# A change to a kernel

A Trainium2 kernel in raw Bass. Each change is traced through the code before it is run; then its result is given, and at the end why.

## The inputs

The reference program's inputs, by name, type and shape:

~~~text
x: float32 [32, 32, 256]
ctx_1024: float32 [32, 257, 256]
L0_xattn_Wq: float32 [256, 256]
L0_xattn_bq: float32 [256]
L0_xattn_Wk: float32 [256, 256]
L0_xattn_bk: float32 [256]
L0_xattn_Wv: float32 [256, 256]
L0_xattn_bv: float32 [256]
L0_xattn_Wo: float32 [256, 256]
L0_xattn_bo: float32 [256]
L0_attn_qkv_w: float32 [256, 768]
L0_attn_qkv_b: float32 [768]
L0_attn_rq_w: float32 [256, 64]
L0_attn_rq_b: float32 [64]
L0_attn_rkv_w: float32 [256, 128]
L0_attn_rkv_b: float32 [128]
L0_attn_rout_w: float32 [64, 256]
L0_attn_rout_b: float32 [256]
L0_attn_out_w: float32 [256, 256]
L0_attn_out_b: float32 [256]
L0_attn_gl_w: float32 [16, 1]
L0_attn_gr_w: float32 [16, 1]
L0_ffn_ln1_w: float32 [256]
L0_ffn_ln1_b: float32 [256]
L0_ffn_w_qkv: float32 [256, 768]
L0_ffn_w_proj: float32 [256, 256]
L0_ffn_ln2_w: float32 [256]
L0_ffn_ln2_b: float32 [256]
L0_ffn_gate_w: float32 [256, 8]
L0_ffn_gate_b: float32 [8]
L0_ffn_w1: float32 [8, 256, 1024]
L0_ffn_w2: float32 [8, 1024, 256]
L1_xattn_Wq: float32 [256, 256]
L1_xattn_bq: float32 [256]
L1_xattn_Wk: float32 [256, 256]
L1_xattn_bk: float32 [256]
L1_xattn_Wv: float32 [256, 256]
L1_xattn_bv: float32 [256]
L1_xattn_Wo: float32 [256, 256]
L1_xattn_bo: float32 [256]
L1_attn_Wq: float32 [256, 1024]
L1_attn_Wkv: float32 [256, 2048]
L1_attn_Wo: float32 [1024, 256]
L1_attn_bo: float32 [256]
L1_attn_rel_emb: float32 [32, 16]
L1_ffn_ln1_weight: float32 [256]
L1_ffn_ln1_bias: float32 [256]
L1_ffn_ln2_weight: float32 [256]
L1_ffn_ln2_bias: float32 [256]
L1_ffn_qkv_weight: float32 [384, 256]
L1_ffn_proj_weight: float32 [256, 256]
L1_ffn_router_weight: float32 [16, 256]
L1_ffn_moe_w1: float32 [16, 512, 256]
L1_ffn_moe_w2: float32 [16, 256, 512]
~~~

## The kernel

This version passes the check below. Parts that the changes do not touch are left out, as marked.

~~~python
import concourse.bass as bass
from concourse import mybir
from contextlib import ExitStack
F32 = mybir.dt.float32
U32 = mybir.dt.uint32
I32 = mybir.dt.int32
ALU = mybir.AluOpType
ACT = mybir.ActivationFunctionType
AX = mybir.AxisListType
P = 128
D = 256
DK = D // P
SEQS, SEQ = 32, 32
TOK = SEQS * SEQ
TILES = TOK // P
SPT = P // SEQ
CTX = 257
HEADS = 16
HD = D // HEADS
HPG = 4
GROUPS = HEADS // HPG
# ... lines 22 to 33 left out
ROWS = {n: (i * D, D) for names in (("L0x_bo", "L0a_bo", "L0f_ln2_w", "L0f_ln2_b", "L0f_gate_b"),
                                    ("L1x_bo", "L1a_bo", "L1f_ln2_w", "L1f_ln2_b")) for i, n in enumerate(names)}
# ... lines 36 to 41 left out
for _name, _n in (("ident", P), ("qmask", HPG), ("scaled_qmask", HPG), ("vmask", HPG), ("fold", SEQ), ("own_batch", SEQS * 8),
                  ("group_mask", GROUPS), ("same_head", P), ("not_first", P), ("row_not_first", 1),
                  ("mask_L0a", SEQ), ("mask_L1f", SEQ), ("before", P), ("ones", P), ("countdown", 16),
# ... lines 45 to 49 left out
    def __init__(self, eng, sem, n=0):
        self.eng, self.sem, self.n = eng, sem, n
# ... lines 52 to 55 left out
def kernel_program(nc, io, out):
    ctx = ExitStack()
    with ctx:
        def sb(name, shape, dt=F32):
            return ctx.enter_context(nc.sbuf_tensor(name, shape, dt))
# ... lines 61 to 69 left out
        xw = sb("xw", [P, 4, DK, D])
# ... lines 71 to 89 left out
        def carve(region, sizes):
            at, got = 0, []
            for n in sizes:
                got.append(region[:, at:at + n])
                at += n
            return got
        zeros = sb("zeros", [P, D])
        zeros_set = sem("zeros_set")
        zeroed = sem("zeroed")
# ... lines 99 to 105 left out
        def shared_signals():
            started = {}
            def signal(name, total):
                if name not in shared:
                    shared[name] = [sem(name), 0]
                handle, count = shared[name]
                started[id(handle)] = count
# ... lines 113 to 119 stand in the diff
                + [DK * HPG * SEQ] * 2 + [D] * 2 + [32] * 2 + [P] * 2 + [DK * SEQS, DK * P, 4 * D])
            ctxT = [t.rearrange("p (k n) -> p k n", k=DK) for t in (ctx_a, ctx_b)]
            kT = [t.rearrange("p (k n) -> p k n", k=DK) for t in (kt_a, kt_b)]
            v = [t.rearrange("p (c n) -> p c n", c=2) for t in (v_a, v_b)]
            probs = [t.rearrange("p (g n) -> p g n", g=GROUPS) for t in (p_a, p_b)]
            probsT = [t.rearrange("p (c g n) -> p c g n", c=2, g=GROUPS) for t in (pt_a, pt_b)]
# ... lines 126 to 133 left out
            wq, wk, wv, wo = (xw[:, i] for i in range(4))
            signal, since = shared_signals()
            w_loaded = signal("xattn_w_loaded", 16 * len(weights))
# ... lines 137 to 169 left out
            x_done = signal("xattn_x_done", TILES // 2)
# ... lines 171 to 178 left out
            def steps(eng, step):
                step(0, 0, first=True)
                step(1, 1)
                with eng.Fori(1, SEQS // 2 - 1) as i:
                    step(2 * i, 0)
# ... lines 184 to 193 stand in the diff
                        eng.wait_ge(v_done, since(v_done) + b - 1)
                    eng.dma_start(ctxT[par], io["ctxT"][bass.ds(b, 1)].rearrange("o p k n -> p (o k) n")) \
                       .then_inc(ctx_loaded[par], 16)
                load(0, 0, after=False)
                load(1, 1, after=False)
# ... lines 199 to 201 left out
            def pool(eng):
# ... lines 203 to 206 left out
                for k in range(DK):
                    eng.tensor_copy(last_rep[:, k], last_ctx[:, k].unsqueeze(2).broadcast_to([P, SEQS, GROUPS])) \
# ... lines 209 to 213 left out
                def build_qbd(b, par, after=True):
                    if after:
                        eng.wait_ge(scores_done, since(scores_done) + 4 * b - 4)
                    eng.tensor_tensor(
                        qbd[par],
                        qT[:, :, bass.ds(b * SEQ, SEQ)].unsqueeze(2).broadcast_to([P, DK, HPG, SEQ]),
                        const("qmask").unsqueeze(1).unsqueeze(3).broadcast_to([P, DK, HPG, SEQ]),
                        ALU.mult).then_inc(qbd_ready, 1)
                eng.wait_ge(qT_ready, since(qT_ready) + 4)
                build_qbd(0, 0, after=False)
                def step(b, par, first=False, last=False):
                    if not last:
                        build_qbd(b + 1, 1 - par, after=not first)
# ... lines 227 to 229 left out
                    eng.tensor_tensor(
                        zlast[par].rearrange("p (i g) -> p i g", g=GROUPS),
                        probs[par][:, :, CTX - 1:CTX].rearrange("p g o -> p o g").broadcast_to([P, 8, GROUPS]),
                        const("own_batch")[:, bass.ds(8 * b, 8)].unsqueeze(2).broadcast_to([P, 8, GROUPS]),
                        ALU.mult).then_inc(z_ready, 1)
                steps(eng, step)
            def pe(eng):
# ... lines 237 to 244 left out
                eng.wait_ge(w_loaded, since(w_loaded) + 64)
# ... lines 246 to 292 left out
                def step(b, par, first=False, last=False):
# ... lines 294 to 297 left out
                    if not last:
# ... lines 299 to 303 left out
                    if not last:
# ... lines 305 to 343 left out
            def act(eng):
# ... lines 345 to 360 left out
                def out_feats(b, par, first=False):
                    eng.wait_ge(collapse_done, since(collapse_done) + b + 1)
                    for m in range(DK):
                        t = eng.activation(featT[:, m, bass.ds(b * SEQ, SEQ)], bank_oT[:, m], ACT.Identity,
                                           bias=col(f"{L}_bv", m))
                    t.then_inc(oT_ready, 1)
                def step(b, par, first=False, last=False):
# ... lines 368 to 377 left out
                    if not last:
# ... lines 379 to 383 left out
            def dve(eng):
                chain = Chain(eng, chain_sem, since(chain_sem))
                x_before(eng)
# ... lines 387 to 405 left out
                eng.tensor_tensor(vlast[0:32].rearrange("p (s g n) -> p s g n", s=4, g=GROUPS),
                                  bank[0:32, 0:2, :].rearrange("p a (b g n) -> p (a b) g n", b=2, g=GROUPS),
                                  const("group_mask")[0:32].unsqueeze(1).unsqueeze(3)
                                  .broadcast_to([32, 4, GROUPS, D // GROUPS]),
                                  ALU.mult).then_inc(vlast_ready, 1)
                def build_obd(b, par):
# ... lines 412 to 415 left out
                    for g in range(GROUPS):
                        t = eng.scalar_tensor_tensor(
# ... lines 418 to 420 left out
                            const("vmask").unsqueeze(2).broadcast_to([P, HPG, HD]), ALU.mult, ALU.mult)
                    t.then_inc(obd_ready, 1)
                def step(b, par, first=False, last=False):
# ... lines 424 to 435 left out
                    for c in range(2):
# ... lines 437 to 439 left out
                        eng.tensor_copy(probsT[par][:, c], bank_pT[c]).then_inc(pT_ready, 1)
# ... lines 441 to 446 left out
                for i in range(TILES // 2):
                    eng.wait_ge(proj_done, since(proj_done) + i + 1)
                    pair = x[:, 2 * i:2 * i + 2].rearrange("p c n -> p (c n)")
                    eng.tensor_tensor(pair, bank[:, i, :], pair, ALU.add).then_inc(x_done, 1)
# ... lines 451 to 457 stand in the diff
            var_ready = signal("norm_var_ready", 1)
            rstd_ready = signal("norm_rstd_ready", 1)
            done = signal("norm_done", TILES)
            def pool(eng):
                eng.wait_ge(constants_set, 1)
                eng.wait_ge(var_ready, since(var_ready) + 1)
                eng.tensor_tensor(rstd[:], vareps[:], minus_half[:], ALU.pow).then_inc(rstd_ready, 1)
            def dve(eng):
                chain = Chain(eng, chain_sem, since(chain_sem))
                before(eng)
                for c in range(TILES):
                    t = eng.bn_stats(stats[:, c], src[:, c])
                chain.link(t)
                for c in range(TILES):
                    t = eng.bn_aggr(moments[:, c], stats[:, c])
                chain.link(t)
                eng.tensor_scalar(vareps[:], moments[:, :, 1], EPS, None, ALU.add).then_inc(var_ready, 1)
                eng.wait_ge(rstd_ready, since(rstd_ready) + 1)
# ... lines 476 to 483 stand in the diff
            NG = GROUPS + (1 if latent else 0)
            LINKS = 5 if latent else 4
            NB = NG * SPT
            (hN, hT, hT4, kT, qbd, vbd, probs, probsT, oT) = carve(
# ... lines 488 to 510 left out
            w_loaded = sem(f"{L}_w_loaded")
# ... lines 512 to 533 left out
            x_done = signal("attn_x_done", TILES)
# ... lines 535 to 558 left out
            def steps(eng, step):
# ... lines 560 to 563 left out
                step(TILES - 1, last=True)
            def sp(eng):
                load_after(eng)
# ... lines 567 to 577 stand in the diff
                    eng.wait_ge(w_loaded, 16 * len(weights))
                    for k in range(DK):
                        for i in range(2):
                            eng.tensor_copy(
                                w_qkv[:, k, (i + 1) * D:(i + 2) * D].rearrange("p (g r d) -> p g r d", g=GROUPS, r=HPG),
                                narrow[:, k, nq + i * LAT:nq + (i + 1) * LAT].rearrange("p (g d) -> p g d", g=GROUPS)
                                .unsqueeze(2).broadcast_to([P, GROUPS, HPG, HD])).then_inc(kv_spread, 1)
                        eng.tensor_copy(w_qkv[:, k, 0:D], narrow[:, k, 0:nq]).then_inc(kv_spread, 1)
                if out_bias is not None:
                    for c in range(TILES):
                        eng.tensor_tensor(dst[:, c], dst[:, c], out_bias, ALU.add).then_inc(bias_added, 1)
                if latent:
                    setup_ready(eng, L)
# ... lines 591 to 596 stand in the diff
            def pe(eng):
                def transposes(c, first=False):
                    eng.wait_ge(hN_ready, since(hN_ready) + c + 1)
# ... lines 600 to 660 left out
                def weigh(c, first=False):
# ... lines 662 to 665 left out
                    for g in range(GROUPS):
                        r = (g % 2) * LAT
                        for j in range(SPT):
                            at = block_at(g, j) * SEQ
                            t = eng.matmul(bank_oT[r:r + LAT, g // 2, j * SEQ:(j + 1) * SEQ], vbd[:, j, g],
                                           probsT[:, at:at + SEQ], start=True, stop=True)
                    if latent:
                        for j in range(SPT):
                            at = block_at(GROUPS, j) * SEQ
                            t = eng.matmul(bank_lat[:, j * SEQ:(j + 1) * SEQ], r_vbd[:, j],
                                           probsT[:, at:at + SEQ], start=True, stop=True)
                    t.then_inc(pv_done, 1)
                def remote(c, first=False):
                    eng.wait_ge(oT_ready, since(oT_ready) + c + 1)
                    if not first:
                        eng.wait_ge(x_done, since(x_done) + c)
# ... lines 682 to 691 left out
                def output(c, first=False):
                    if latent:
                        eng.wait_ge(mixT_ready, c + 1)
                    else:
                        eng.wait_ge(oT_ready, since(oT_ready) + c + 1)
                        if not first:
                            eng.wait_ge(x_done, since(x_done) + c)
# ... lines 699 to 701 left out
                def step(c, first=False, second=False, last=False):
# ... lines 703 to 705 left out
                    if not last:
# ... lines 707 to 717 left out
                eng.wait_ge(w_loaded, 16 * len(weights))
# ... lines 719 to 809 left out
            def dve(eng):
                def softmax(c, first=False):
# ... lines 812 to 837 left out
                    eng.transpose(probsT, probs).then_inc(pT_ready, 1)
# ... lines 839 to 873 left out
                def add_output(c):
                    eng.wait_ge(out_done, since(out_done) + c + 1)
                    to = dst[:, bass.ds(c, 1)].rearrange("p o n -> p (o n)")
                    eng.tensor_tensor(to, bank_out, to, ALU.add).then_inc(x_done, 1)
# ... lines 878 to 896 left out
            def x_after(eng):
                eng.wait_ge(x_done, since(x_done) + TILES)
            return dict(sp=sp, pool=pool, pe=pe, act=act, dve=dve), x_after
        def experts_top1(L, tok, normed, wb, gate_w, gate_b, before):
            scr_in, scr_out = io["scratch_in0"], io["scratch_out0"]
            E, HID, NBLK = 8, 1024, TILES + 8 - 1
# ... lines 903 to 908 left out
            def small(name, shape, dt=F32):
                return sb(f"{L}_{name}", [P] + shape, dt)
# ... lines 911 to 921 left out
            owner = small("owner", [NBLK], I32)
# ... lines 923 to 943 left out
            x_done = sem(f"{L}_x_done")
# ... lines 945 to 948 left out
            def steps(eng, step):
# ... lines 950 to 952 left out
                step(NBLK - 1, last=True)
            def sp(eng):
                eng.dma_start(gw[:], gate_w).then_inc(gate_loaded, 16)
                def load(b, wait=True):
                    if wait:
                        eng.wait_ge(inT_done, b)
                    eng.dma_start(block_in, scr_in[bass.ds(b * P, P), :]).then_inc(in_loaded, 16)
# ... lines 960 to 963 left out
            def pool(eng):
                eng.wait_ge(zeroed, 32)
                for c in range(TILES):
                    eng.wait_ge(slot_ready, 1)
                    eng.indirect_dma_start(scr_in, bass.IndirectOffsetOnAxis(ap=slot[:, c:c + 1], axis=0),
                                           normed[:, c], None, bounds_check=NBLK * P - 1,
                                           oob_is_err=False).then_inc(scattered, 16)
                def keep(b):
                    eng.wait_ge(out_ready, b + 1)
                    eng.dma_start(scr_out[bass.ds(b * P, P), :], block_out).then_inc(out_kept, 16)
# ... lines 974 to 977 left out
                for c in range(TILES):
                    eng.indirect_dma_start(back[:, c], None, scr_out,
                                           bass.IndirectOffsetOnAxis(ap=slot[:, c:c + 1], axis=0),
                                           bounds_check=NBLK * P - 1, oob_is_err=False).then_inc(gathered[c // 4], 16)
            gathered = [sem(f"{L}_gathered{i}") for i in range(2)]
            def pe(eng):
# ... lines 984 to 999 left out
                eng.matmul(bank[:, 5, 0:TILES * E], const("before"), flat, start=True, stop=False,
# ... lines 1001 to 1007 left out
                def transpose_in(b, first=False):
                    eng.wait_ge(in_loaded, 16 * b + 16)
# ... lines 1010 to 1020 stand in the diff
                                           big[:, bass.ds(e * (DK * HID) + k * HID + i * 512, 512)],
                                           start=k == 0, stop=k == DK - 1)
                    t.then_inc(up_done, 1)
                def transpose_hidden(b, first=False):
                    eng.wait_ge(hid_ready, b + 1)
                    if not first:
                        eng.wait_ge(hidT_ready, b)
# ... lines 1028 to 1053 stand in the diff
                    eng.wait_ge(sT_done, i + 1)
                    eng.activation(hT[:, :, 2 * i * P:(2 * i + 2) * P].rearrange("p k (c n) -> p c k n", c=2),
                                   bank[:, i, :].rearrange("p (c k n) -> p c k n", c=2, k=DK),
# ... lines 1057 to 1068 left out
            def dve(eng):
                chain = Chain(eng, chain_sem)
                before(eng)
                chain.link(eng.tensor_tensor(normed, normed, w_norm.unsqueeze(1).broadcast_to([P, TILES, D]),
                                             ALU.mult))
                eng.tensor_tensor(normed, normed, b_norm.unsqueeze(1).broadcast_to([P, TILES, D]), ALU.add) \
# ... lines 1075 to 1077 left out
                chain.link(eng.tensor_tensor(logits[:], bank[:, 4, 0:TILES * E].rearrange("p (c e) -> p c e", e=E),
                                             gate_b.unsqueeze(1).broadcast_to([P, TILES, E]), ALU.add))
                chain.link(eng.tensor_reduce(best[:], logits[:], AX.X, ALU.max))
                chain.link(eng.tensor_tensor(onehot[:], logits[:], best[:].unsqueeze(2).broadcast_to([P, TILES, E]),
                                             ALU.is_equal))
                chain.link(eng.tensor_tensor(logits[:], onehot[:], const("countdown")[:, 8:16].unsqueeze(1)
                                             .broadcast_to([P, TILES, E]), ALU.mult))
                chain.link(eng.tensor_reduce(best[:], logits[:], AX.X, ALU.max))
                eng.tensor_tensor(onehot[:], logits[:], best[:].unsqueeze(2).broadcast_to([P, TILES, E]),
# ... lines 1087 to 1091 left out
                chain.link(eng.tensor_tensor(grid, count[:].unsqueeze(2).broadcast_to([P, E, TILES]),
                                             const("multiples").unsqueeze(1).broadcast_to([P, E, TILES]),
# ... lines 1094 to 1096 left out
                chain.link(eng.tensor_tensor(upto, n_blocks[:].unsqueeze(1).broadcast_to([P, E, E]),
# ... lines 1098 to 1100 left out
                chain.link(eng.tensor_tensor(ended, block_end[:].unsqueeze(1).broadcast_to([P, NBLK, E]),
                                             const("iota")[:, 0:NBLK].unsqueeze(2).broadcast_to([P, NBLK, E]),
                                             ALU.is_le))
                chain.link(eng.tensor_reduce(owner_f[:], ended, AX.X, ALU.add))
                eng.tensor_scalar(owner[:], owner_f[:], float(E - 1), None, ALU.min).then_inc(owner_ready, 1)
                chain.link(eng.tensor_tensor(block_end[:], block_end[:], n_blocks[:], ALU.subtract))
                chain.link(eng.tensor_scalar(block_end[:], block_end[:], float(P), None, ALU.mult))
                chain.link(eng.tensor_tensor(logits[:], bank[:, 5, 0:TILES * E].rearrange("p (c e) -> p c e", e=E),
                                             block_end[:].unsqueeze(1).broadcast_to([P, TILES, E]), ALU.add))
# ... lines 1110 to 1129 left out
                def step(b, first=False, last=False):
                    if not last:
# ... lines 1132 to 1136 left out
                for c in range(TILES):
                    if c % 4 == 0:
                        eng.wait_ge(gathered[c // 4], 16 * 4)
                    eng.tensor_tensor(x[:, c], x[:, c], back[:, c], ALU.add).then_inc(x_done, 1)
            def x_after(eng):
                eng.wait_ge(x_done, TILES)
            return dict(sp=sp, pool=pool, pe=pe, act=act, dve=dve), x_after
        def wide_attention(L, src, emb, before, load_after, banks_free):
# ... lines 1145 to 1151 left out
            probsT, rel_bias = carve(big[:, 28672:], [HEADS * P, HEADS * SEQ])
            probsT = probsT.rearrange("p (a n) -> p a n", a=HEADS)
# ... lines 1154 to 1160 left out
            w_loaded = sem(f"{L}_w_loaded")
            bias_added = sem(f"{L}_bias_added")
            blocks_cleared = sem(f"{L}_blocks_cleared")
# ... lines 1164 to 1179 left out
            x_done = sem(f"{L}_x_done")
# ... lines 1181 to 1186 left out
            def steps(eng, step):
# ... lines 1188 to 1190 left out
                step(TILES - 1, last=True)
            def sp(eng):
                load_after(eng)
                for dram, tile in ((w_rows("L1_attn_Wq"), wq), (w_rows("L1_attn_Wkv"), wkv),
                                   (io["L1_attn_Wo"].rearrange("(k p) n -> p k n", p=P), wo),
                                   (io["buckets"].rearrange("b (k n) -> b k n", k=SEQ), buckets), (emb, emb_sb[:])):
                    eng.dma_start(tile, dram).then_inc(w_loaded, 16)
            def pool(eng):
                before(eng)
                eng.memset(probsT, 0.0).then_inc(blocks_cleared, 1)
                def stage_in(c, wait=True):
# ... lines 1202 to 1207 stand in the diff
                    eng.tensor_tensor(x[:, c], x[:, c], row(f"{L}_bo"), ALU.add).then_inc(bias_added, 1)
                with eng.Fori(1, TILES) as c:
                    stage_in(c)
            def pe(eng):
                eng.wait_ge(w_loaded, 80)
# ... lines 1213 to 1250 left out
                def weigh(c, first=False):
# ... lines 1252 to 1255 left out
                    for h in range(HEADS):
                        r = (h % 2) * WHD
                        t = eng.matmul(bank_oT[r:r + WHD, h // 2], v_w[:, h * WHD:(h + 1) * WHD],
                                       probsT[:, (h % 2) * 8 + h // 2], start=True, stop=True)
                    t.then_inc(pv_done, 1)
                def output(c, first=False):
                    eng.wait_ge(oT_ready, c + 1)
                    if not first:
                        eng.wait_ge(x_done, c)
# ... lines 1265 to 1288 left out
            def act(eng):
# ... lines 1290 to 1315 left out
                def step(c, first=False, last=False):
                    if not last:
# ... lines 1318 to 1320 left out
                    if not last:
# ... lines 1322 to 1326 left out
            def dve(eng):
                before(eng)
# ... lines 1329 to 1334 left out
                def softmax(c, first=False):
# ... lines 1336 to 1348 left out
                    eng.tensor_tensor(s3, s3, row_max[:].unsqueeze(2).broadcast_to([P, HEADS, SEQ]), ALU.subtract) \
# ... lines 1350 to 1353 left out
                    link(eng.tensor_tensor(s3, s3, inv_sum[:].unsqueeze(2).broadcast_to([P, HEADS, SEQ]), ALU.mult))
                    if first:
                        eng.wait_ge(blocks_cleared, 1)
                    else:
                        eng.wait_ge(pv_done, c)
                    for j in range(SPT):
                        own = slice(j * SEQ, (j + 1) * SEQ)
                        t = eng.transpose(probsT[own, :, own], s3[own])
                    t.then_inc(pT_ready, 1)
                def add_output(c):
                    eng.wait_ge(out_done, c + 1)
                    to = x[:, bass.ds(c, 1)].rearrange("p o n -> p (o n)")
                    eng.tensor_tensor(to, bank_out, to, ALU.add).then_inc(x_done, 1)
                def step(c, first=False, last=False):
                    if not first:
                        add_output(c - 1)
                    if not last:
                        softmax(c + 1)
                softmax(0, first=True)
                eng.wait_ge(bias_added, TILES)
                steps(eng, step)
                add_output(TILES - 1)
            def x_after(eng):
                eng.wait_ge(x_done, TILES)
            return dict(sp=sp, pool=pool, pe=pe, act=act, dve=dve), x_after
        def experts_top2(L, tok, normed, wb, router, before, load_after):
            scr_in, scr_out = io["scratch_in1"], io["scratch_out1"]
            E, HID, CAP, HALF = 16, 512, 160, 80
            ROWS_E = E * CAP
            KH = HID // P
# ... lines 1384 to 1390 left out
            back = [back1.rearrange("p (c n) -> p c n", c=TILES),
                    xw[:].rearrange("p i k n -> p (i k) n")]
            w_norm, b_norm = wb
            def small(name, shape, dt=F32):
                return sb(f"{L}_{name}", [P] + shape, dt)
# ... lines 1396 to 1407 left out
            w_loaded = sem(f"{L}_w_loaded")
# ... lines 1409 to 1430 left out
            x_done = sem(f"{L}_x_done")
# ... lines 1432 to 1434 left out
            def expert_rows(dram, e):
                return dram[bass.ds(e * CAP, CAP), :].rearrange("(i p) n -> p i n", p=HALF)
            def steps(eng, step):
# ... lines 1438 to 1440 left out
                step(E - 1, last=True)
            def sp_weights(eng):
                load_after(eng)
                eng.dma_start(gw[:], router).then_inc(gate_loaded, 16)
                for i, (name, k) in enumerate((("L1_ffn_w1T", DK), ("L1_ffn_w2T", KH))):
                    for e in range(0, E, 2):
                        at = i * 16384 + e * 1024
                        eng.dma_start(big[:, at:at + 2048].rearrange("p (e k n) -> p e k n", e=2, k=k),
                                      io[name][e:e + 2].rearrange("e (k p) n -> p e k n", p=P)).then_inc(w_loaded, 16)
            def sp(eng):
# ... lines 1451 to 1458 left out
            def pool(eng):
                eng.wait_ge(zeroed, 32)
                for i in range(2):
                    eng.wait_ge(slot_ready, i + 1)
                    for c in range(TILES):
                        eng.indirect_dma_start(scr_in, bass.IndirectOffsetOnAxis(ap=slot_to[i][:, c:c + 1], axis=0),
# ... lines 1465 to 1473 left out
                for c in range(TILES):
                    for i in range(2):
                        eng.indirect_dma_start(back[i][:, c], None, scr_out,
                                               bass.IndirectOffsetOnAxis(ap=slot_from[i][:, c:c + 1], axis=0),
                                               bounds_check=ROWS_E - 1,
                                               oob_is_err=False).then_inc(gathered[c // 4], 16)
            def pe(eng):
# ... lines 1481 to 1512 left out
                def up(e, first=False):
                    eng.wait_ge(inT_ready, e + 1)
                    eng.wait_ge(w_up_ready, e + 1)
                    for i in range(2):
                        if not first:
                            eng.wait_ge(hid_ready, 2 * e + i - 1)
                        for m in range(2):
                            at = (2 * i + m) * P
                            for k in range(DK):
                                t = eng.matmul(bank_up[i][:, m], w_up3[:, k, at:at + P], rows_inT[:, k],
                                               start=k == 0, stop=k == DK - 1)
                        t.then_inc(up_done, 1)
                def down(e, first=False):
                    if not first:
                        eng.wait_ge(out_ready, e)
                    for i in range(2):
                        for k in range(KH):
                            if i == 0 and k % 2 == 0:
                                eng.wait_ge(hid_ready, 2 * e + 1 + k // 2)
                            t = eng.matmul(bank_down[:, i], hidT[:, k, i * HALF:(i + 1) * HALF],
                                           big[:, bass.ds(e * (KH * D) + 16384 + k * D, D)],
                                           start=k == 0, stop=k == KH - 1)
                    t.then_inc(down_done, 1)
                def step(e, first=False, last=False):
                    if not last:
                        transpose_in(e + 1)
                    down(e, first=first)
                    if not last:
                        up(e + 1)
                eng.wait_ge(w_loaded, 16 * E)
                transpose_in(0, first=True)
                up(0, first=True)
# ... lines 1545 to 1563 left out
            def dve(eng):
                chain = Chain(eng, chain_sem)
                before(eng)
                setup_ready(eng, L)
                chain.link(eng.tensor_tensor(normed, normed, w_norm.unsqueeze(1).broadcast_to([P, TILES, D]),
                                             ALU.mult))
                eng.tensor_tensor(normed, normed, b_norm.unsqueeze(1).broadcast_to([P, TILES, D]), ALU.add) \
                   .then_inc(scaled_ready, 2)
                chain.link(eng.tensor_tensor(x[:], x[:], tok, ALU.add))
                def over_experts(v):
                    return v.unsqueeze(2).broadcast_to([P, TILES, E])
                def over_tiles(v):
                    return v.unsqueeze(1).broadcast_to([P, TILES, E])
# ... lines 1577 to 1609 left out
                def features_in(e, first=False):
                    if not first:
                        eng.wait_ge(up_done, 2 * e)
                    eng.tensor_copy(w_up, big[:, bass.ds(e * (DK * HID), DK * HID)]).then_inc(w_up_ready, 1)
# ... lines 1614 to 1620 left out
                def step(e, first=False, last=False):
                    if not last:
                        features_in(e + 1)
                    rows_back(e, first=first)
                eng.wait_ge(w_loaded, 16 * E)
                features_in(0, first=True)
                steps(eng, step)
                for c in range(TILES):
# ... lines 1629 to 1633 left out
                    eng.scalar_tensor_tensor(x[:, c], back[1][:, c], top[1][:, c:c + 1], x[:, c], ALU.mult,
                                             ALU.add).then_inc(x_done, 1)
            w_up3 = w_up.rearrange("p (k n) -> p k n", k=DK)
            def x_after(eng):
                eng.wait_ge(x_done, TILES)
            return dict(sp=sp, sp_weights=sp_weights, pool=pool, pe=pe, act=act, dve=dve), x_after
        def x_start(eng):
            eng.wait_ge(x_loaded, 16)
        layers = []
        def add(made):
            layers.append(made[0])
            return made[1]
        def w_rows(name):
# ... lines 1647 to 1653 stand in the diff
        after_L0a = add(self_attention(
            "L0a", tokA, x,
            [(w_rows("L0_attn_qkv_w"), w_qkv), (w_rows("L0_attn_out_w"), w_out), (w_rows("L0_attn_rq_w"), rq_w),
             (w_rows("L0_attn_rkv_w"), rkv_w), (io["L0_attn_rout_w"], rout_w[0:LAT])],
            w_qkv, w_out, after, mask="mask_L0a", latent=(rq_w, rkv_w, rout_w, gate_l), out_bias=row("L0a_bo")))
        experts_loaded = sem("experts_loaded")
        def load_experts(eng):
            after_L0x(eng)
            for e in range(8):
                eng.dma_start(big[:, e * 2048:(e + 1) * 2048].rearrange("p (k n) -> p k n", k=DK),
                              io["L0_ffn_w1"][e].rearrange("(k p) n -> p k n", p=P)).then_inc(experts_loaded, 16)
            for e in range(8):
# ... lines 1666 to 1668 left out
                eng.dma_start(big[:, at:at + 2048].rearrange("p (k n) -> p k n", k=8),
                              io["L0_ffn_w2"][e].rearrange("(k p) n -> p k n", p=P)).then_inc(experts_loaded, 16)
        xw_flat = xw[:].rearrange("p i k n -> p (i k n)")
        f_qkv, f_out = (t.rearrange("p (k n) -> p k n", k=DK) for t in carve(xw_flat, [DK * 3 * D, DK * D]))
        after = add(norm_tokens("L0f_norm1", x, tokA, after_L0a))
        after = add(norm_tokens("L0f_norm2", tokA, tokB, after))
        L0f = self_attention(
            "L0f", tokB, tokA, [(w_rows("L0_ffn_w_qkv"), f_qkv), (w_rows("L0_ffn_w_proj"), f_out)],
            f_qkv, f_out, after, ln=("L0f_ln1_w", "L0f_ln1_b"), bias=False, load_after=after_L0x)
        layers.append(dict(sp=L0f[0].pop("sp")))
# ... lines 1679 to 1685 stand in the diff
        def load_rows(eng):
            after_L0m(eng)
# ... lines 1688 to 1697 stand in the diff
            after_L1a(eng)
            eng.dma_start(io["scratch_x"].rearrange("(c p) n -> p c n", p=P), x[:]).then_inc(x_kept, 16)
            eng.wait_ge(x_kept, 16)
            turned = io["scratch_x"].rearrange("(i c j) n -> j i c n", j=SPT, c=TILES)
            for j in range(SPT):
                eng.dma_start(x[j * SEQ:(j + 1) * SEQ], turned[j]).then_inc(x_turned, 16)
        def after_turn(eng):
            eng.wait_ge(x_turned, 16 * SPT)
        layers.append(dict(sp=turn_x))
        after = add(norm_tokens("L1f_norm1", x, tokA, after_turn))
        after = add(norm_tokens("L1f_norm2", tokA, tokB, after))
        L1f, after = self_attention(
# ... lines 1710 to 1716 stand in the diff
                                  w_rows("L1_ffn_router_weightT"), after, after_L1a)
        layers.insert(len(layers) - 4, dict(sp=L1m.pop("sp_weights")))
        layers.append(L1m)
        block = ctx.enter_context(nc.Block())
        @block.sync
        def _(sync):
            sync.dma_start(x[:], io["x"].rearrange("(c p) d -> p c d", p=P)).then_inc(x_loaded, 16)
            sync.dma_start(consts[:], io["consts"]).then_inc(setup_loaded, 16)
            sync.dma_start(cols[:], io["cols"]).then_inc(setup_loaded, 16)
            sync.dma_start(rows[:], io["rows0"].broadcast_to([P, NROWS])).then_inc(setup_loaded, 16)
            for layer in layers:
                if "sp" in layer:
                    layer["sp"](sync)
            after(sync)
            turned = out.rearrange("(i c j) n -> j i c n", j=SPT, c=TILES)
            for j in range(SPT):
                sync.dma_start(turned[j], x[j * SEQ:(j + 1) * SEQ]).then_inc(out_stored, 16)
            sync.wait_ge(out_stored, 16 * SPT)
        @block.gpsimd
# ... lines 1736 to 1746 stand in the diff
        @block.tensor
        def _(pe):
            for layer in layers:
# ... lines 1750 to 1752 left out
        def _(act):
            for layer in layers:
# ... lines 1755 to 1757 left out
        def _(dve):
            for layer in layers:
                if "dve" in layer:
                    layer["dve"](dve)
def _shape_constants():
    import numpy as np
    p = np.arange(P)
    first, second = p % SEQ, p // SEQ
    earlier = first[:, None] < first[None]
    table = {
# ... lines 1768 to 1779 left out
        "before": p[:, None] < p[None],
# ... lines 1781 to 1801 left out
def kernel(**inputs):
# ... lines 1803 to 1840 left out
    for n in ("Wq", "Wk", "Wv", "Wo"):
        arrays["L0_xattn_" + n] = a["L0_xattn_" + n]
# ... lines 1843 to 1847 left out
    for n in ("Wq", "Wk", "Wv", "Wo"):
        arrays["L1_xattn_" + n] = a["L1_xattn_" + n].T
    for n in ("Wq", "Wkv", "Wo", "rel_emb"):
# ... lines 1851 to 1857 left out
    io = {k: nc.dram_tensor("in_" + k, v.shape, mybir.dt.from_np(v.dtype), kind="ExternalInput").ap()
          for k, v in arrays.items()}
    out = nc.dram_tensor("out", (TOK, D), F32, kind="ExternalOutput").ap()
    for name, n in (("scratch_in0", 15 * P), ("scratch_out0", 15 * P), ("scratch_in1", 20 * P),
                    ("scratch_out1", 20 * P), ("scratch_x", TOK)):
        io[name] = nc.dram_tensor(name, (n, D), F32, kind="Internal").ap()
# ... lines 1864 to 1866 left out
~~~

## The check

Each version is built for the chip and then run in the instruction-level simulator with its race detector on. The run must end, and the outputs must be finite and agree with the reference within bounds. A version can fail by a data race, a semaphore race, a deadlock, NaN or inf, wrong values, a read of memory that it has not written, or a refusal by the build. The simulator fills memory that was never written with NaN and refuses most reads of bytes that still belong to an earlier tile.

## Change 1, to the kernel above

~~~diff
--- before.py
+++ after.py
@@ -113,7 +113,7 @@
                 shared[name][1] += total
                 return handle
             return signal, lambda handle: started[id(handle)]
-        def cross_attention(L, weights, x_before):
+        def cross_attention(L, weights, x_before, weights_before):
             (ctx_a, ctx_b, kt_a, kt_b, v_a, v_b, p_a, p_b, pt_a, pt_b, qbd_a, qbd_b, o_a, o_b,
              z_a, z_b, zt_a, zt_b, last_ctx, last_rep, vlast) = carve(
                 big, [DK * CTX] * 2 + [DK * CTX] * 2 + [2 * D] * 2 + [GROUPS * CTX] * 2 + [2 * GROUPS * P] * 2
@@ -184,10 +184,12 @@
                     step(2 * i + 1, 1)
                 step(SEQS - 2, 0)
                 step(SEQS - 1, 1, last=True)
+            def sp_weights(eng):
+                weights_before(eng)
+                for i, w in enumerate(weights):
+                    eng.dma_start(xw[:, i], w.rearrange("(k p) n -> p k n", p=P)).then_inc(w_loaded, 16)
             def sp(eng):
                 x_before(eng)
-                for i, w in enumerate(weights):
-                    eng.dma_start(xw[:, i], w.rearrange("(k p) n -> p k n", p=P)).then_inc(w_loaded, 16)
                 eng.dma_start(last_ctx, io["ctx_lastT"].rearrange("(k p) s -> p k s", p=P)).then_inc(last_loaded, 16)
                 def load(b, par, after=True):
                     if after:
@@ -451,7 +453,7 @@
             featN = qT[:].rearrange("p k (c n) -> p (k c) n", n=D)
             def x_after(eng):
                 eng.wait_ge(x_done, since(x_done) + TILES // 2)
-            return dict(sp=sp, pool=pool, pe=pe, act=act, dve=dve), x_after
+            return dict(sp=sp, sp_weights=sp_weights, pool=pool, pe=pe, act=act, dve=dve), x_after
         def norm_tokens(L, src, dst, before, more=()):
             signal, since = shared_signals()
             chain_sem = signal("norm_chain", 2)
@@ -476,8 +478,8 @@
                 for c in range(TILES):
                     eng.tensor_scalar(dst[:, c], src[:, c], moments[:, c, 0:1], rstd[:, c:c + 1],
                                       ALU.subtract, ALU.mult).then_inc(done, 1)
-            def after(eng):
-                eng.wait_ge(done, since(done) + TILES)
+            def after(eng, tiles=TILES):
+                eng.wait_ge(done, since(done) + tiles)
             return dict(pool=pool, dve=dve), after
         def self_attention(L, src, dst, weights, w_qkv, w_out, before, mask=None, ln=None, bias=True,
                            latent=None, spread_kv=None, out_bias=None, load_after=lambda eng: None):
@@ -567,11 +569,11 @@
                 for dram, tile in weights:
                     eng.dma_start(tile, dram).then_inc(w_loaded, 16)
             def pool(eng):
-                before(eng)
                 def stage_in(c, wait=True):
                     if wait:
                         eng.wait_ge(nT_done, since(nT_done) + c)
                     eng.tensor_copy(hN, src[:, bass.ds(c, 1)].rearrange("p o n -> p (o n)")).then_inc(hN_ready, 1)
+                before(eng, 1)
                 stage_in(0, wait=False)
                 if spread_kv:
                     narrow, nq = spread_kv
@@ -591,6 +593,7 @@
                     for w, v in ((gate_l, "L0a_gl"), (gate_r, "L0a_gr")):
                         eng.tensor_tensor(w, const("same_head"), col(v).broadcast_to([P, P]), ALU.mult) \
                            .then_inc(gate_w_ready, 1)
+                before(eng)
                 stage_in(1)
                 with eng.Fori(2, TILES) as c:
                     stage_in(c)
@@ -1010,11 +1013,12 @@
                     for k in range(DK):
                         t = eng.transpose(bank_inT[:, k], block_in[:, k * P:(k + 1) * P], ident)
                     t.then_inc(inT_done, 1)
-                def up(b, first=False):
+                def expert(b):
+                    return eng.value_load(owner[0:1, bass.ds(b, 1)], min_val=0, max_val=E - 1)
+                def up(b, e, first=False):
                     eng.wait_ge(inT_ready, b + 1)
                     if not first:
                         eng.wait_ge(hid_ready, b)
-                    e = eng.value_load(owner[0:1, bass.ds(b, 1)], min_val=0, max_val=E - 1)
                     for i in range(2):
                         for k in range(DK):
                             t = eng.matmul(bank_up[i], block_inT[:, k],
@@ -1028,26 +1032,27 @@
                     for k in range(HID // P):
                         t = eng.transpose(bank_hT[k // 4][:, k % 4], hid[:, k * P:(k + 1) * P], ident)
                     t.then_inc(hidT_done, 1)
-                def down(b, first=False):
+                def down(b, e, first=False):
                     eng.wait_ge(hidT_ready, b + 1)
                     if not first:
                         eng.wait_ge(out_ready, b)
-                    e = eng.value_load(owner[0:1, bass.ds(b, 1)], min_val=0, max_val=E - 1)
                     for k in range(HID // P):
                         t = eng.matmul(bank_down, hidT[:, k], big[:, bass.ds(e * (HID // P * D) + 16384 + k * D, D)],
                                        start=k == 0, stop=k == HID // P - 1)
                     t.then_inc(down_done, 1)
                 def step(b, first=False, last=False):
-                    if not last:
+                    own = expert(b)
+                    if not last:
+                        following = expert(b + 1)
                         transpose_in(b + 1)
                     transpose_hidden(b, first=first)
                     if not last:
-                        up(b + 1)
-                    down(b, first=first)
+                        up(b + 1, following)
+                    down(b, own, first=first)
                 eng.wait_ge(owner_ready, 1)
                 eng.wait_ge(experts_loaded, 16 * 16)
                 transpose_in(0, first=True)
-                up(0, first=True)
+                up(0, expert(0), first=True)
                 steps(eng, step)
             def act(eng):
                 for i in range(TILES // 2):
@@ -1202,6 +1207,7 @@
                     if wait:
                         eng.wait_ge(nT_done, c)
                     eng.tensor_copy(hN, src[:, bass.ds(c, 1)].rearrange("p o n -> p (o n)")).then_inc(hN_ready, 1)
+                before(eng, 1)
                 stage_in(0, wait=False)
                 setup_ready(eng, L)
                 for c in range(TILES):
@@ -1647,7 +1653,16 @@
             return io[name].rearrange("(k p) n -> p k n", p=P)
         tokA = featT[:].rearrange("p k (c n) -> p (k c) n", n=D)
         tokB = qT[:].rearrange("p k (c n) -> p (k c) n", n=D)
-        after_L0x = add(cross_attention("L0x", [io["L0_xattn_" + w] for w in ("Wq", "Wk", "Wv", "Wo")], x_start))
+        L0x, after_L0x = cross_attention("L0x", [io["L0_xattn_" + w] for w in ("Wq", "Wk", "Wv", "Wo")], x_start,
+                                         lambda eng: None)
+        layers += [dict(sp=L0x.pop("sp_weights")), L0x]
+        def zero_scratch(eng):
+            eng.wait_ge(zeros_set, 1)
+            for name in ("scratch_in0", "scratch_in1"):
+                n = io[name].shape[0] // P
+                eng.dma_start(io[name].rearrange("(b p) n -> p b n", p=P),
+                              zeros[:].unsqueeze(1).broadcast_to([P, n, D])).then_inc(zeroed, 16)
+        layers.append(dict(pool=zero_scratch))
         after = add(norm_tokens("L0a_norm", x, tokA, after_L0x))
         w_qkv, w_out, rq_w, rkv_w, rout_w, gate_l = carve(saw, [DK * 3 * D, DK * D, DK * LAT, DK * 2 * LAT, D, P])
         w_qkv, w_out, rq_w, rkv_w = (t.rearrange("p (k n) -> p k n", k=DK) for t in (w_qkv, w_out, rq_w, rkv_w))
@@ -1679,7 +1694,9 @@
         early = len(layers)
         layers.append(dict(sp=load_experts))
         layers.append(L0f[0])
-        after = add(norm_tokens("L0f_norm3", tokA, tokB, L0f[1]))
+        after_L0f = L0f[1]
+        after = add(norm_tokens("L0f_norm3", tokA, tokB, after_L0f))
+        before_experts = len(layers)
         after = add(experts_top1("L0m", tokA, tokB, (row("L0f_ln2_w"), row("L0f_ln2_b")),
                                  w_rows("L0_ffn_gate_w"), row("L0f_gate_b"), after))
         after_L0m = after
@@ -1688,10 +1705,12 @@
             eng.dma_start(rows[:, 0:NROWS1], io["rows1"].broadcast_to([P, NROWS1])).then_inc(setup_loaded, 16)
         narrow, s_qkv, s_out = (t.rearrange("p (k n) -> p k n", k=DK) for t in
                                 carve(saw, [DK * 384, DK * 3 * D, DK * D]))
-        L1x, after_L1x = cross_attention("L1x", [io["L1_xattn_" + w] for w in ("Wq", "Wk", "Wv", "Wo")], after_L0m)
+        L1x, after_L1x = cross_attention("L1x", [io["L1_xattn_" + w] for w in ("Wq", "Wk", "Wv", "Wo")], after_L0m,
+                                         after_L0f)
         L1a_norm, after = norm_tokens("L1a_norm", x, tokA, after_L1x)
         L1a, after_L1a = wide_attention("L1a", tokA, io["L1_attn_rel_emb"], after, after_L0m, after_L1x)
-        layers += [dict(sp=load_rows), dict(sp=L1a.pop("sp")), L1x, L1a_norm, L1a]
+        layers.insert(before_experts, dict(sp=L1x.pop("sp_weights")))
+        layers += [dict(sp=load_rows), L1x, L1a_norm, L1a]
         x_kept = sem("x_kept")
         x_turned = sem("x_turned")
         def turn_x(eng):
@@ -1710,7 +1729,7 @@
             "L1f", tokB, tokA, [(w_rows("L1_ffn_qkv_weightT"), narrow), (w_rows("L1_ffn_proj_weightT"), s_out)],
             s_qkv, s_out, after, mask="mask_L1f", ln=("L1f_ln1_w", "L1f_ln1_b"), bias=False,
             spread_kv=(narrow, D), load_after=after_L0a)
-        layers.insert(early, dict(sp=L1f.pop("sp")))
+        layers.insert(early + 1, dict(sp=L1f.pop("sp")))
         layers.append(L1f)
         after = add(norm_tokens("L1f_norm3", tokA, tokB, after))
         L1m, after = experts_top2("L1m", tokA, tokB, (row("L1f_ln2_w"), row("L1f_ln2_b")),
@@ -1736,11 +1755,6 @@
         def _(pool):
             pool.memset(minus_half[:], -0.5).then_inc(constants_set, 1)
             pool.memset(zeros[:], 0.0).then_inc(zeros_set, 1)
-            pool.wait_ge(zeros_set, 1)
-            for name in ("scratch_in0", "scratch_in1"):
-                n = io[name].shape[0] // P
-                pool.dma_start(io[name].rearrange("(b p) n -> p b n", p=P),
-                               zeros[:].unsqueeze(1).broadcast_to([P, n, D])).then_inc(zeroed, 16)
             for layer in layers:
                 if "pool" in layer:
                     layer["pool"](pool)
~~~

### Trace

1. The hunks, in order.
 - `cross_attention` takes `weights_before`. The four `xw[:, i]` DMAs (semaphore `w_loaded`) move from `sp` to a new `sp_weights`, which is returned.
 - `norm_tokens`' `after` takes `tiles`; its wait is on `done`.
 - `self_attention`'s pool: the opening `before(eng)` becomes `before(eng, 1)` ahead of `stage_in(0)`. The full `before(eng)` now sits ahead of `stage_in(1)`. Touched: `src`, `hN`, `dst`, `hN_ready`, `bias_added`.
 - `experts_top1`'s pe: `value_load` of `owner` is hoisted into `step` and passed to `up` and `down`.
 - `wide_attention`'s pool gains `before(eng, 1)`.
 - The zeroing of `scratch_in0/1` becomes a pool layer after L0x (`zeros_set`, `zeroed`).
 - List edits: L1x's weight DMAs are inserted at `before_experts`, L1a's `sp` stays in its layer, and L1f's weights go in at `early + 1`.

2. L0x weights. `sp_weights` calls `lambda eng: None`, then issues 4 DMAs of +16, so 64. The tensor engine waits `since(w_loaded) + 64` = 64. Nothing earlier in the printed program writes `xw`, and the loads come from external inputs. The wait on the full 64 covers all four transfers. Closed.

3. L1x weights. Does the early load overwrite `xw` while it holds `f_qkv` and `f_out`? Those belong to L0f. The new block first runs `weights_before`, which is `after_L0f`, a wait on L0f's `attn_x_done` for all TILES outputs. Each `add_output(c)` follows `out_done`, so the projections, and through the chain the qkv matmuls, are finished. Count: L0x contributed 64, `since` for L1x is 64, and L1x waits for 128. L0x's wait at 64 cannot be met by these later increments before it should be, since the sync queue reaches them only after L0f is complete. Closed.

4. List positions. `layers.insert(before_experts, ...)` runs before `layers.insert(early + 1, ...)`, and `early` is the smaller index, so the second insertion only shifts the first. The sync queue then has `load_experts` (after L0x), L1f weights (after L0a), the L1x weights (after L0f), then the experts layer. Each wait is on work by other engines whose own loads precede it on this queue: L0f's loads are in the dictionary appended before `early`. No cycle appears.

5. The L1a weights now go out after L1x's sync program instead of before it. Their consumer waits `w_loaded` 80, and `load_after` still runs first. Delay alone results.

6. Zeroing. `zero_scratch` waits `zeros_set` 1 on the queue that issued the memset, then adds 2 × 16 = 32 to `zeroed`. Both expert layers' pool programs wait `zeroed` 32 before scattering. The layer is placed after L0x and before L0m and L1m on the pool queue. Closed.

7. Expert index. `owner_ready` is waited on before `up(0, expert(0), ...)`. In `step`, `expert(b + 1)` is skipped on the last step, so the largest index is NBLK - 1 = 14, inside `owner`'s 15. `own` is the block's own expert and `following` is the next one's, matching `down(b, own)` and `up(b + 1, following)`. The values equal those of the earlier code.

8. The narrowed wait, first use. Does `before(eng, 1)` find the parameter? The `before` given to L0a, L0f, L1f and L1a is each time the result of `norm_tokens`, whose `after(eng, tiles=TILES)` accepts it. The wait is `since(done) + 1`. Norm's loop issues c = 0 first with `.then_inc(done, 1)`, so the value 1 above the start means tile 0 is written. `stage_in(0)` reads only `src[:, 0]`. Later `stage_in(1)` and the loop from 2 to 7 come after the full `before(eng)`. The reads of `src` are covered.

9. What stands between the two waits? For L0a the call is `"L0a", tokA, x`, with `out_bias=row("L0a_bo")`, so `dst` is `x`. There `spread_kv` is None, so its wait on `w_loaded` is not run. The next lines are
 `for c in range(TILES): eng.tensor_tensor(dst[:, c], dst[:, c], out_bias, ALU.add).then_inc(bias_added, 1)`,
 which write `x[:, 0]` to `x[:, 7]`. Only afterwards comes `setup_ready` and the moved `before(eng)`.

10. Who else touches `x` then? L0a's norm is `norm_tokens("L0a_norm", x, tokA, after_L0x)`. On VectorE it runs, for c = 0 to 7, `eng.tensor_scalar(dst[:, c], src[:, c], moments[:, c, 0:1], rstd[:, c:c + 1], ...)`, where `src` is `x`. By hand: at c = 0 `done` rises to 1 above its start. GpSimd passes, copies `tokA[:, 0]` to `hN`, and adds the bias to `x[:, 0]`, which is safe because the norm's read of tile 0 is complete. Next it writes `x[:, 1]`. VectorE's read of `x[:, 1]` raises `done` to 2, and nothing on the pool queue waits for 2. The same holds for tiles 2 to 7, up to `x[:, 7]` against `done` = 8. Does another semaphore order them? `stage_in(0, wait=False)` waits on nothing, and the bias loop itself holds no wait. The Trainium skill's overview says engines run in parallel and synchronise only through semaphores, so issue order gives nothing here. The earlier code had `before(eng)`, a wait for all 8, ahead of the loop; that ordering went with the move. This is an unordered read on VectorE against a write on GpSimd of the same SBUF bytes.

11. The other callers. L0f passes `bias=False` and no `out_bias`, so the loop is absent. L1f has `spread_kv`, whose copies read `narrow` and write `w_qkv` in `saw`, not the normed tiles. L1a keeps `before(eng)` at the top of its pool program, ahead of the memset of `probsT` and of the `x` bias adds. The added `before(eng, 1)` there is already met, and its bias loop stays ordered behind all eight norm reads.

12. Weighing. The one fault found is in L0a: bias adds into `x[:, 1..7]` follow a wait for one normalised tile only, while the norm still has to read those tiles. It depends on no data and is unordered on every schedule, so the detector should report it in the first layers. Had the timing also mixed values, wrong normalised tokens would follow, but the race is met first. The expert index, weight and zeroing moves close. Forecast: a data race on `x` between L0a's norm and its pool bias add.

Verdict before the run: it fails with a data race (chance of passing: 4 in 100).

### Result

The version failed with a data race.

~~~text
RaceCondition: Single-core race (core 0)
WRITE(x) without proper synchronization with prior op READ(x) which is DVE instruction #437, but this WRITE is only synchronized with DVE instructions through #436.
Prior Instruction I-5024 : DVE TensorScalarPtr out=[dt.float32@featT_set+256:[[2048, 128], [1, 256]]] in=[dt.float32@x_set+256:[[2048, 128], [1, 256]], dt.float32@moments_set+2:[[16, 128], [1, 1]], dt.float32@rstd_set+1:[[8, 128], [1, 1]]] op0=AluOpType.subtract reverse0=False op1=AluOpType.mult reverse1=False apply_transpose=False is_tensor_scalar_addr=False is_scalar_tensor_tensor=False is_tensor_tensor_scan=False negate_second_output=False  update:S[norm_done]++1
Current Instruction I-342 :  PL TensorTensor out=[dt.float32@x_set+256:[[2048, 128], [1, 256]]] in=[dt.float32@x_set+256:[[2048, 128], [1, 256]], dt.float32@rows_set+256:[[1352, 128], [1, 256]]] op=AluOpType.add  update:S[L0a_bias_added]++1
~~~

## Trying a fix

Step 10 found it. The prior READ, I-5024 (DVE #437), is L0a's norm at `x_set+256`, offset 1 * 256, hence `x[:, 1]`; the WRITE, I-342, is the pool's bias add there, ordered only through #436. Each add needs its own tile's `done` count.

~~~diff
--- before.py
+++ after.py
@@ -588,4 +588,5 @@
                 if out_bias is not None:
                     for c in range(TILES):
+                        before(eng, c + 1)
                         eng.tensor_tensor(dst[:, c], dst[:, c], out_bias, ALU.add).then_inc(bias_added, 1)
                 if latent:
~~~

Norm tile c raises `done` to c + 1 above its start, so each bias add now follows the norm's read of that tile. VectorE's norm loop waits on nothing from this pool loop, so no cycle arises. `stage_in(0)` still needs one tile only. The remaining risk lies in what the race hid: the early L1x load overwrites `xw` during L0m, whose left-out carving may use it. Chance of passing: 80 in 100.

The patched version passed the check.

The run confirms the repair in the simulator; the patched version was not run on a chip. The patch cures the fault: the adds follow the norm tile by tile, and the early `stage_in(0)` stays. It gives up adds ahead of their tile's normalisation. The wait at c = 0 repeats one already met. That `xw` might be in use during L0m was a guess at left-out lines; the check reported no such race.

## Why change 1 failed

A write on one engine must follow another engine's earlier read of the same bytes through a semaphore. The rule is in the code and the message; the Trainium skill's architecture overview adds that engines run in parallel, ordered only through semaphores. Before change 1 the full `before(eng)` at the top of the pool program protected the bias loop. A chip is exposed too: a late VectorE read would normalise biased values.

The trace in hindsight. The forecast of a data race was right. Step 10 decided it, and step 9 had found the lines between the two waits. Step 3's count holds: L0x's four loads give 4 × 16 = 64, L1x waits for 128, and `after_L0f` holds L1x's loads back until L0f is complete. Step 11 holds as well: the other callers needed no such wait, and the patched version passed with change only to the bias loop.

To carry over. When a full wait is narrowed to its first tile and the full wait moved later, check every instruction between the two for writes to buffers that the signalling engine is still reading or writing, not only for reads of its output.
